# A change to a kernel

A Trainium2 kernel in raw Bass. Each change is traced through the code before it is run; then its result is given, and at the end why.

## The kernel

This version passes the check below. Parts that the changes do not touch are left out, as marked.

~~~python
from contextlib import ExitStack
import numpy as np
import concourse.bass as bass
from concourse import mybir
F32 = mybir.dt.float32
F32R = mybir.dt.float32r
BF16 = mybir.dt.bfloat16
F16 = mybir.dt.float16
I32 = mybir.dt.int32
ALU = mybir.AluOpType
ACT = mybir.ActivationFunctionType
AX = mybir.AxisListType
P = 128
D = 512
KD = D // P
ROWS = 2048
S = 64
CHUNK = 512
TPC = CHUNK // P
NCH = ROWS // CHUNK
NT = ROWS // P
# ... lines 22 to 31 left out
HD = 128
G = H // KVH
NCL = 64
LN_EPS = 1e-5
L0_EPS = 1e-6
L1_EPS = 1e-5
OFF = -3e38
SHARED = KD * G * HD + KD * 2 * HD + G * D + KD * CHUNK
# ... lines 40 to 50 left out
def split_mm(pe, out, a_hi, a_lo, b_hi, b_lo, first, last):
    pe.matmul(out, a_hi, b_hi, start=first, stop=False)
    pe.matmul(out, a_lo, b_hi, start=False, stop=False)
    return pe.matmul(out, a_hi, b_lo, start=False, stop=last)
class Prep:
    def __init__(self, nc, ctx, mem):
        self.m = mem
        sem = lambda n: ctx.enter_context(nc.semaphore(n))
        self.var = sem("ln_var_steps")
        self.rstd, self.shift, self.norm, self.ps = sem("ln_rstd"), sem("ln_shift"), sem("ln_norm"), sem("xT_ps")
        self.hi, self.lo = sem("xT_hi_done"), sem("xT_lo_done")
    def dve_stats(self, dve, p, cn, tiles=range(TPC)):
# ... lines 63 to 75 left out
        dve.tensor_scalar(m.ln_ve[:, :], m.ln_mv[:, :, 1], LN_EPS, ACT_UP ** -2, ALU.add, ALU.mult).then_inc(self.var, 1)
    def pool_rstd(self, pool, p):
        m = self.m
        pool.wait_ge(self.var, 3 * p + 3)
        pool.tensor_tensor(m.ln_rs[:, :], m.ln_ve[:, :], m.neg_half[:, 0:TPC], ALU.pow).then_inc(self.rstd, 1)
        pool.wait_ge(self.rstd, p + 1)
        pool.tensor_tensor(m.ln_sh[:, :], m.ln_nm[:, :], m.ln_rs[:, :], ALU.mult).then_inc(self.shift, 1)
    def dve_norm(self, dve, p, cn):
        m = self.m
        dve.wait_ge(self.rstd, p + 1)
        for t in range(TPC):
            ins = dve.tensor_scalar(m.xln[:, t, :], m.x[:, bass.ts(cn * TPC + t, D)], m.ln_mv[:, t, 0:1],
                                    m.ln_rs[:, t:t + 1], ALU.subtract, ALU.mult)
        ins.then_inc(self.norm, 1)
    def act_norm(self, act, p, cn):
        m = self.m
        act.wait_ge(self.shift, p + 1)
        act.wait_ge(self.ps, p * KD)
        for t in range(TPC):
            ins = act.activation(m.xln[:, t, :], m.x[:, bass.ts(cn * TPC + t, D)], ACT.Identity, bias=m.ln_sh[:, t:t + 1],
                                 scale=m.ln_rs[:, t:t + 1])
        ins.then_inc(self.norm, 1)
    def pe_transpose(self, pe, p, banks, ks=range(KD)):
        m = self.m
        pe.wait_ge(self.norm, p + 1)
        for k in ks:
            for t in range(TPC):
                ins = pe.transpose(banks[k][:, t * P:(t + 1) * P], m.xln[:, t, k * P:(k + 1) * P], m.ident[:, :])
            ins.then_inc(self.ps, 1)
    def act_hi(self, act, p, banks, xT_hi, ks=range(KD)):
        for k in ks:
            act.wait_ge(self.ps, p * KD + k + 1)
            act.copy(xT_hi[:, k, :], banks[k][:, :]).then_inc(self.hi, 1)
    def dve_lo(self, dve, p, banks, xT_hi, xT_lo, ks=range(KD)):
        for k in ks:
            dve.wait_ge(self.hi, p * KD + k + 1)
            dve.tensor_tensor(xT_lo[:, k, :], banks[k][:, :], xT_hi[:, k, :], ALU.subtract).then_inc(self.lo, 1)
    def wait_ready(self, pe, p, k=KD - 1):
        pe.wait_ge(self.lo, p * KD + k + 1)
class Mem:
    pass
def persistent(nc, ctx):
    m = Mem()
    sb = lambda n, s, d=F32: ctx.enter_context(nc.sbuf_tensor(n, s, d))
    m.x = sb("x_res", [P, NT * D])
    m.xT_hi, m.xT_lo = sb("xT_hi", [P, KD, CHUNK], F16), sb("xT_lo", [P, KD, CHUNK], F16)
    m.shared = sb("shared", [P, SHARED])
    m.xln = sb("xln", [P, TPC, D])
    m.ident = sb("ident", [P, P])
    m.ones = sb("ones", [P, 1])
    m.neg_half = sb("neg_half", [P, TPC * G])
    m.ln_st, m.ln_mv = sb("ln_st", [P, TPC, 6]), sb("ln_mv", [P, TPC, 2])
    m.ln_ve, m.ln_rs = sb("ln_ve", [P, TPC]), sb("ln_rs", [P, TPC])
    m.ln_nm, m.ln_sh = sb("ln_nm", [P, TPC]), sb("ln_sh", [P, TPC])
# ... lines 130 to 134 left out
    m.bank = [ctx.enter_context(nc.psum_tensor(f"bank{i}", [P, 512], F32)) for i in range(8)]
    return m
def stage_l0_attention(nc, m, prep, fw, a):
    with ExitStack() as ctx:
        sb = lambda n, s, d=F32: ctx.enter_context(nc.sbuf_tensor("a0_" + n, s, d))
        a0_sems = []
# ... lines 141 to 147 stand in the diff
                 for n in range(2)]
        w_hi = [sb(f"w{n}_hi", [P, KD, D], F32R) for n in "qk"]
        w_lo = [sb(f"w{n}_lo", [P, KD, D], F32R) for n in "qk"]
        w1_raw = [m.shared[:, n * W1P:(n + 1) * W1P] for n in range(2)]
        bq, bk, fnw, wqk = (m.shared[:, 2 * W1P + n * D:2 * W1P + (n + 1) * D] for n in range(4))
        craw = m.shared[:, 2 * W1P + 4 * D:2 * W1P + 6 * D]
        w1_part, w1_pow, w1_scale = sb("w1_part", [P, 4]), sb("w1_pow", [P, 2]), sb("w1_scale", [P, 2])
# ... lines 155 to 183 stand in the diff
        s_wmx, s_wmT, s_w1s = sem("w1_max_steps"), sem("w1_max_ps"), sem("w1_scaled")
        c1_raw = fw.c1_raw[:, :, :].rearrange("p k f -> p (k f)")
# ... lines 186 to 191 stand in the diff
        x_rows, c_rows = a.x.rearrange("(n p) d -> n p d", p=P), a.ctx.rearrange("(n p) d -> n p d", p=P)
        def run(body, tail=None):
            def go(eng):
                body(0, first=True)
                for n in range(1, NT - 2):
                    body(n)
                body(NT - 2, ahead=False)
                body(NT - 1, ahead=False, project=False)
                if tail:
                    tail(NT - 1)
            return go
        @block.sync
        def _(sp):
# ... lines 205 to 219 stand in the diff
            sp.wait_ge(wl_ok, 2 * KD)
            sp.wait_ge(c_zero, 2)
# ... lines 222 to 229 stand in the diff
            pool.memset(m.ident[:, :], 0.0).then_inc(ident_ok, 1)
            pool.memset(m.neg_half[:, :], -0.5).then_inc(half_ok, 1)
            pool.wait_ge(ident_ok, 1)
            pool.affine_select(out=m.ident[:, :], in_=m.ident[:, :], compare_op=ALU.not_equal, fill=1.0, base=0,
                               pattern=[[-1, P]], channel_multiplier=1).then_inc(ident_ok, 1)
            pool.memset(m.ones[:, :], 1.0).then_inc(half_ok, 1)
            pool.memset(fw.c1_raw[:, :, :], 0.0).then_inc(c_zero, 1)
# ... lines 237 to 279 stand in the diff
                pool.wait_ge(cl_ok, 1)
                pool.tensor_tensor(fw.c2st[64:96, :], fw.c2_raw[64:96, :], fw.c2st[64:96, :], ALU.subtract).then_inc(cl_ok, 1)
                pool.wait_ge(cl_ok, 2)
# ... lines 283 to 307 stand in the diff
                act.wait_ge(s_kT, n + 1)
                act.copy(kT_hi[:, :, :], blk(bkT)).then_inc(s_kTh, 1)
            def load_w1(n, p):
# ... lines 311 to 315 left out
            def split_w1(s):
# ... lines 317 to 319 left out
                act.wait_ge(w1_in[p % 2], 16 * (p // 2 + 3))
                act.activation(w1_piece(s), w1_piece(s), ACT.Copy, scale=w1_scale[:, 0:1]).then_inc(s_w1s, 1)
                act.wait_ge(s_w1s, s + 1)
# ... lines 323 to 344 stand in the diff
                    split_w1(SPLIT_AT[n])
                if project and not ahead:
                    act.activation(c1_raw, c1_raw, ACT.Copy, scale=w1_scale[:, 1:2]).then_inc(s_w1s, 1)
# ... lines 348 to 400 stand in the diff
                dve.wait_ge(s_kTh, n + 1)
                dve.tensor_tensor(kT_lo[:, :, :], blk(bkT), kT_hi[:, :, :], ALU.subtract).then_inc(s_kTl, 1)
            def attended(n):
                dve.wait_ge(s_att, n + 1)
                dve.wait_ge(s_rden, n + 1)
                xt = m.x[:, bass.ts(n, D)]
# ... lines 407 to 442 stand in the diff
                    w1_spread()
                if n == 5:
                    w1_scales()
# ... lines 446 to 456 left out
            def w1_scales():
                dve.wait_ge(s_wmT, 1)
                dve.tensor_reduce(w1_top[:, :], b_s[:, 2 * P:4 * P].rearrange("p (w n) -> p w n", w=2), AX.X, ALU.max)\
# ... lines 460 to 468 left out
                dve.tensor_scalar(fw.w1_out[:, :], w1_inv[:, 0:1], 1.0 / ACT_UP, None, ALU.mult).then_inc(s_wmx, 1)
                dve.reciprocal(w1_scale[:, :], w1_inv[:, :]).then_inc(s_wmx, 1)
            dve.memset(off[:, :], OFF).then_inc(off_ok, 1)
# ... lines 472 to 495 stand in the diff
        def _(pe):
            def rows_T(n):
                pe.wait_ge(s_xn, n + 1)
# ... lines 499 to 517 stand in the diff
                    ins = pe.transpose(bqT[:, k * P:(k + 1) * P], qb[:, k * P:(k + 1) * P], m.ident[:, :])
                ins.then_inc(s_qT, 1)
            def k_T(n):
                pe.wait_ge(s_kn, n + 1)
                for k in range(KD):
                    ins = pe.transpose(bkT[:, k * P:(k + 1) * P], kn[:, k * P:(k + 1) * P], m.ident[:, :])
                ins.then_inc(s_kT, 1)
            def attend(n):
                pe.wait_ge(s_pTl, n + 1)
                pe.wait_ge(s_fl, n + 1)
                pe.wait_ge(s_rden, n + 1)
                row = bass.ts(n % RING, D)
# ... lines 530 to 536 stand in the diff
                if n == 6:
                    pe.wait_ge(s_wmx, 8)
                for k in range(KD):
                    ins = split_mm(pe, b_s[:, 0:P], qT_hi[:, k, :], qT_lo[:, k, :], kT_hi[:, k, :], kT_lo[:, k, :],
# ... lines 541 to 543 left out
                    rows_T(n + 2)
                if not first:
# ... lines 546 to 551 stand in the diff
                    for w in range(2):
# ... lines 553 to 566 stand in the diff
            run(body, attend)(pe)
    return a0_sems
# ... lines 569 to 579 left out
def stage_sparse_ffn(nc, m, prep, fw, r, a):
    with ExitStack() as ctx:
        sb = lambda n, s, d=F32: ctx.enter_context(nc.sbuf_tensor("f0_" + n, s, d))
        sem = lambda n: ctx.enter_context(nc.semaphore("f0_" + n))
        bank = m.bank
        i_banks, h_banks, hT_banks, o_banks = bank[0:2], bank[2:4], bank[4:6], bank[6:8]
        low_bank = bank[7]
        prep_banks = [bank[0], bank[1], bank[4], bank[5]]
# ... lines 588 to 602 left out
        raw_in, wh_ok, wl_ok = [sem("raw0_in"), sem("raw1_in")], sem("w2_hi_ok"), sem("w2_ok")
# ... lines 604 to 611 left out
        def _(sp):
            for n in range(NP):
                if n >= 2:
                    sp.wait_ge(wl_ok, n - 1)
# ... lines 616 to 623 left out
        def _(pool):
# ... lines 625 to 633 left out
            def split_w2(n):
                cols = slice(n * PW, (n + 1) * PW)
                pool.wait_ge(wh_ok, n + 1)
                pool.tensor_tensor(w2_lo[:, cols], raw[n % 2], w2_hi[:, cols], ALU.subtract).then_inc(wl_ok, 1)
# ... lines 638 to 653 left out
        def _(act):
            def low_hi(c):
                act.wait_ge(s_low, c + 1)
                act.activation(low[:, :], low_bank[0:RK3, :], ACT.Copy, scale=LOW_DOWN).then_inc(s_lowh, 1)
# ... lines 658 to 662 left out
            def split_w2(n):
                act.wait_ge(raw_in[n % 2], 16 * (n // 2 + 1))
                act.copy(w2_hi[:, n * PW:(n + 1) * PW], raw[n % 2]).then_inc(wh_ok, 1)
# ... lines 666 to 680 left out
        def _(dve):
# ... lines 682 to 703 left out
            def hidden_lo(n, g):
                w = TG[g].stop - TG[g].start
                dve.wait_ge(s_hTh, n * NQ + g + 1)
                dve.tensor_tensor(hT_lo[:, TG[g], :], hT_banks[g % 2][:, 0:w * P].rearrange("p (j s) -> p j s", s=P),
                                  hT_hi[:, TG[g], :], ALU.subtract).then_inc(s_hTl, 1)
            def add_out(n, odd):
                dve.wait_ge(s_o, n + 1)
                xt = m.x[:, bass.ts(n, D)]
                dve.scalar_tensor_tensor(xt, o_banks[odd][:, :], fw.w1_out[:, :], xt, ALU.mult, ALU.add).then_inc(s_x, 1)
            def chunk(c, first=False):
                dve.wait_ge(s_lowh, c + 1)
                dve.scalar_tensor_tensor(low[32:64, :], low_bank[32:64, :], LOW_DOWN, low[32:64, :], ALU.mult,
                                         ALU.subtract).then_inc(s_lowl, 1)
# ... lines 717 to 749 left out
        def _(pe):
# ... lines 751 to 758 left out
            def out_rows(n, g, odd, free=True, split=False):
                pe.wait_ge(s_hTl, n * NQ + g + 1)
                if split:
                    pe.wait_ge(wl_ok, -(-TG[g].stop * D // PW))
# ... lines 763 to 820 left out
def stage_l1_attention_gated_ffn(nc, m, prep, r, a, done_sems):
    p0 = NCH
    with ExitStack() as ctx:
        sb = lambda n, s, d=F32: ctx.enter_context(nc.sbuf_tensor("a1_" + n, s, d))
        sem = lambda n: ctx.enter_context(nc.semaphore("a1_" + n))
        bank = m.bank
        NB = TPC * 2
        q_raw, kv_raw, o_raw = r.q, r.kv, r.o
        craw = [r.c, sb("craw", [P, KD, CHUNK])]
# ... lines 830 to 832 left out
        xT_hi = [m.xT_hi] + [sb(f"xT_hi{c}", [P, KD, CHUNK], F16) for c in range(1, NCH)]
        xT_lo = [m.xT_lo] + [sb(f"xT_lo{c}", [P, KD, CHUNK], F16) for c in range(1, NCH)]
        cT_hi = [sb(f"cT_hi{c}", [P, KD, CHUNK], F16) for c in range(NCH)]
        cT_lo = [sb(f"cT_lo{c}", [P, KD, CHUNK], F16) for c in range(NCH)]
        qT_hi, qT_lo = sb("qT_hi", [P, 2, NB, P], F16), sb("qT_lo", [P, 2, NB, P], F16)
        q2 = sb("q2", [P, 2, NB, P])
        v_hi, v_lo = ([sb(f"v_{w}{e}", [P, TPC, HD], F16) for e in range(2)] for w in ("hi", "lo"))
        kn = sb("kn", [P, TPC, HD])
# ... lines 841 to 846 left out
        kss, kve, krs = sb("kss", [P, TPC]), sb("kve", [P, TPC]), sb("krs", [P, TPC])
        qss, qve, qrs = sb("qss", [P, TPC * G]), sb("qve", [P, TPC * G]), sb("qrs", [P, TPC * G])
# ... lines 849 to 854 left out
        wqk = sb("wqk", [P, 1])
# ... lines 856 to 860 left out
        woh_ok, wol_ok, s_cTh, s_cTl = sem("wo_hi_ok"), sem("wo_ok"), sem("cT_hi_ok"), sem("cT_ok")
        s_kv, s_kvact, s_vl, s_kve, s_krs, s_kn = (sem("kv_ps"), sem("kv_act"), sem("v_ok"), sem("kve_ok"),
                                                   sem("krs_ok"), sem("kn_ok"))
        s_kT, s_kTh, s_kTl = sem("kT_ps"), sem("kT_hi_ok"), sem("kT_ok")
        s_q, s_qact, s_ql, s_qss, s_qve, s_qrs = (sem("q_ps"), sem("q_act"), sem("q_ok"), sem("qss_ps"),
                                                  sem("qve_ok"), sem("qrs_ok"))
# ... lines 867 to 886 left out
        bias, col_sel = craw[0][:, 0, :], craw[0][:, 1, :]
# ... lines 888 to 900 left out
        gw_in, cent_in, const_in, out_in = gsem("w_in"), gsem("cent_in"), gsem("const_in"), gsem("out_written")
# ... lines 902 to 916 left out
        prep_banks = [bank[2], bank[3], bank[0], bank[1]]
# ... lines 918 to 929 left out
        def _(sp):
            sp.dma_start(craw[1][:, :, :], a.ctxT[1]).then_inc(c_in[1], 16)
            sp.dma_start(mask[0:S, :], a.mask).then_inc(mask_in, 16)
            sp.dma_start(mask[S:P, :], a.mask).then_inc(mask_in, 16)
            sp.wait_ge(s_cTl, 1)
            sp.dma_start(craw[0][:, :, :], a.ctxT[2]).then_inc(c_in[0], 16)
# ... lines 936 to 941 left out
            sp.wait_ge(s_cTl, 2)
            sp.dma_start(craw[1][:, :, :], a.ctxT[3]).then_inc(c_in[1], 16)
            sp.wait_ge(s_cTl, 3)
            sp.dma_start(bias, a.l1_b.partition_broadcast(P)).then_inc(const_in, 16)
            sp.wait_ge(s_cTl, 4)
# ... lines 947 to 957 left out
            for n in range(NT):
                sp.wait_ge(s_out, n + 1)
                sp.dma_start(out_tiles[n], m.x[:, bass.ts(n, D)]).then_inc(out_in, 16)
            sp.wait_ge(out_in, 16 * NT)
        @block.gpsimd
        def _(pool):
            def add_mask(i, u):
                pool.wait_ge(s_sc, i * 2 + u + 1)
                pool.tensor_tensor(blocks(prob[u][:, :]), blocks(prob[u][:, :]),
                                   mask[:, :].unsqueeze(1).broadcast_to([P, NB, S]), ALU.add).then_inc(s_mk, 1)
            def normalise(i, u):
                pool.wait_ge(s_rden, i * 2 + u + 1)
                pool.tensor_tensor(blocks(prob[u][:, :]), blocks(prob[u][:, :]),
                                   rden[:, u * NB:(u + 1) * NB].unsqueeze(2).broadcast_to([P, NB, S]),
                                   ALU.mult).then_inc(s_p, 1)
            def roots(n):
                pool.wait_ge(s_kve, n + 1)
                pool.tensor_tensor(krs[:, :], kve[:, :], m.neg_half[:, 0:TPC], ALU.pow).then_inc(s_krs, 1)
                pool.wait_ge(s_qve, n + 1)
                pool.tensor_tensor(qrs[:, :], qve[:, :], m.neg_half[:, :], ALU.pow).then_inc(s_qrs, 1)
# ... lines 978 to 996 left out
            for n in range(NT):
                xt = m.x[:, bass.ts(n, D)]
                pool.wait_ge(s_t, n + 1)
                pool.wait_ge(s_b, n + 1)
                pool.tensor_tensor(xt, xt, gated[n % TPC], ALU.add).then_inc(s_out, 1)
        @block.scalar
        def _(act):
            def split_q(n):
                act.wait_ge(s_ws, n * 5 + 5)
                act.activation(wq_hi[:, :, :], q_raw, ACT.Copy, scale=wscale[:, 0:1]).then_inc(wqh_ok, 1)
# ... lines 1007 to 1012 left out
            def split_o(n):
                act.wait_ge(s_x, n * NCH * TPC + 1)
                act.activation(wo_hi[:, :, :], o_raw, ACT.Copy, scale=wscale[:, 3:4]).then_inc(woh_ok, 1)
            def split_ctx(c):
                act.wait_ge(s_cs, c * 5)
                act.activation(cT_hi[c][:, :, :], craw[c % 2][:, :, :], ACT.Copy, scale=cscale[:, c:c + 1]).then_inc(s_cTh, 1)
# ... lines 1019 to 1022 left out
            def keys_values(n, b, e):
# ... lines 1024 to 1026 left out
                for u in range(2):
                    ins = act.activation(kn[:, 2 * b + u, :], kv[:, u, 0:HD], ACT.Square, scale=KV_DOWN,
                                         accum_out=kss[:, 2 * b + u:2 * b + u + 1])
# ... lines 1030 to 1042 left out
            def gated_exps(c):
# ... lines 1044 to 1046 left out
                for t in range(TPC):
                    col = slice(c * TPC + t, c * TPC + t + 1)
                    ins = act.activation(ex[c % 2][:, t, :], logits_of(c)[:, t, :], ACT.Exp, scale=logit_inv[:, :],
                                         bias=gnm10[:, col], accum_out=gden[:, col])
# ... lines 1051 to 1125 left out
        def _(dve):
# ... lines 1127 to 1200 left out
            def add_out(c, i, t):
                dve.wait_ge(s_o, i * TPC + t + 1)
                xt = m.x[:, bass.ts(c * TPC + t, D)]
# ... lines 1204 to 1223 left out
            def key_squares(c, n):
                dve.tensor_scalar(kve[:, :], kss[:, :], 1.0 / HD, keps[:, c:c + 1], ALU.mult, ALU.add).then_inc(s_kve, 1)
# ... lines 1226 to 1282 left out
            def gated_split():
                dve.wait_ge(gwh_ok, 1)
                dve.scalar_tensor_tensor(gw_lo, gw_raw[:, :, :], gscale[:, 0:1], gw_hi, ALU.mult, ALU.subtract).then_inc(gwl_ok, 1)
                dve.wait_ge(gwh_ok, 2)
                dve.scalar_tensor_tensor(cent_lo, cent_raw, gscale[:, 1:2], cent_hi, ALU.mult, ALU.subtract).then_inc(gwl_ok, 1)
# ... lines 1288 to 1317 left out
            def gated_rows(n):
                _, _, dn = dense_tile(n)
                xt = m.x[:, bass.ts(n, D)]
# ... lines 1321 to 1325 left out
                dve.scalar_tensor_tensor(xt, bias, row_sel[:, n:n + 1], xt, ALU.mult, ALU.add).then_inc(s_b, 1)
            def body(c, g, fresh=False, ahead=True, more=True):
                i = g * NCH + c
                prepare = fresh and c < NCH - 2
                dve.wait_ge(s_qrs, i + 1)
# ... lines 1331 to 1441 left out
            for k in range(KD):
                dve.wait_ge(wqh_ok, k + 1)
                dve.scalar_tensor_tensor(wq_lo[:, k, :], q_raw[:, k, :], wscale[:, 0:1], wq_hi[:, k, :], ALU.mult,
                                         ALU.subtract).then_inc(wql_ok if k == KD - 1 else wq0_ok, 1)
# ... lines 1446 to 1452 left out
            dve.wait_ge(s_cTh, 1)
            dve.scalar_tensor_tensor(cT_lo[0][:, :, :], craw[0][:, :, :], wscale[:, 4:5], cT_hi[0][:, :, :], ALU.mult,
                                     ALU.subtract).then_inc(s_cTl, 1)
# ... lines 1456 to 1479 left out
            dve.tensor_tensor(bias, bias, col_sel, ALU.mult).then_inc(s_colsel, 1)
# ... lines 1481 to 1484 left out
        def _(pe):
# ... lines 1486 to 1490 left out
            def query(c, n, j, weights=None, fresh=None, first=False):
# ... lines 1492 to 1506 left out
                ins.then_inc(s_q, 1)
# ... lines 1508 to 1520 left out
            def query_squares_T(n, t, first=False):
# ... lines 1522 to 1527 left out
                ins.then_inc(s_qss, 1)
            def keys_T(n):
                pe.wait_ge(s_kn, n + 1)
# ... lines 1531 to 1533 left out
            def scores(i, u):
                if u == 0:
                    pe.wait_ge(s_kTl, i + 1)
                    pe.wait_ge(s_ql, (i + 1) * G)
                    pe.wait_ge(s_qve, i + 1)
# ... lines 1539 to 1590 left out
            def body(c, g, fresh=False, ahead=True, more=True):
# ... lines 1592 to 1597 left out
                if fresh:
                    pe.wait_ge(s_cm, (c + 1) * 2)
                    pe.transpose(cmax_bank[:, 0:P], cmax_b[:, :], m.ident[:, :]).then_inc(s_cmT, 1)
# ... lines 1601 to 1629 left out
                if more:
                    if fresh:
                        pe.wait_ge(s_cTl, c + 2)
# ... lines 1633 to 1657 left out
            pe.wait_ge(s_cTl, 1)
# ... lines 1659 to 1681 left out
def network(nc, a):
    with ExitStack() as ctx:
        m = persistent(nc, ctx)
        prep = Prep(nc, ctx, m)
        r = Mem()
        cut = [0, KD * G * HD, KD * (G + 2) * HD, KD * (G + 2) * HD + G * D, SHARED]
        r.q, r.kv, r.o, r.c = (m.shared[:, lo:hi].rearrange("p (k f) -> p k f", k=KD) for lo, hi in zip(cut, cut[1:]))
# ... lines 1689 to 1699 left out
def kernel(**inputs):
    import concourse.bacc as bacc
    from concourse.bass_utils import run_bass_kernel_spmd
    given = {n: np.asarray(v) for n, v in inputs.items()}
    def blocks(w, *lead):
        return w.reshape(*lead, -1, P, w.shape[-1]).swapaxes(-3, -2)
    ctx_rows = given["ctx_4096"].reshape(ROWS, D)
    wk = given["L1_xattn_Wk"].T.reshape(D, KVH, HD)
    wv = given["L1_xattn_Wv"].T.reshape(D, KVH, HD)
    laid = {
        "x": given["x"].reshape(ROWS, D),
# ... lines 1711 to 1716 stand in the diff
        "l0_bk": given["L0_xattn_Wk_b"],
        "l0_fnw": given["L0_xattn_fn_w"],
        "l0_qnw": given["L0_xattn_qn_w"],
        "l0_knw": given["L0_xattn_kn_w"],
        "c1": blocks(given["L0_ffn_c1_w"].T),
        "c2": given["L0_ffn_c2_w"].T,
        "w1": blocks(given["L0_ffn_w1"].T).reshape(P, KD * INTER),
        "w2": blocks(given["L0_ffn_w2t"]).reshape(P, NI * D),
        "l1_wq": blocks(given["L1_xattn_Wq"].T.reshape(D, KVH, G * HD).swapaxes(0, 1), KVH),
        "l1_wkv": blocks(np.concatenate([wk, wv], axis=2).swapaxes(0, 1), KVH),
        "l1_wo": blocks(given["L1_xattn_Wo"].T.reshape(KVH, G * HD, D), KVH),
        "l1_qnw": given["L1_xattn_q_norm_w"].reshape(HD, 1),
        "l1_knw": given["L1_xattn_k_norm_w"].reshape(HD, 1),
        "l1_w": blocks(given["L1_ffn_weight"].T),
        "l1_b": given["L1_ffn_bias"],
        "cent": blocks(given["L1_ffn_centroids"].T),
        "assign": given["L1_ffn_assignments"],
# ... lines 1734 to 1744 left out
~~~

## The check

Each version is built for the chip and then run in the instruction-level simulator with its race detector on. The run must end, and the outputs must be finite and agree with the reference within bounds. A version can fail by a data race, a semaphore race, a deadlock, NaN or inf, wrong values, a read of memory that it has not written, or a refusal by the build. The simulator fills memory that was never written with NaN and refuses most reads of bytes that still belong to an earlier tile. The race detector takes semaphore waits and drains, with what follows from them, as order. Queue order serves between TensorE's matmuls and transposes, except in the row-tile case below; on another engine it does not order a compute instruction's write after an earlier compute instruction's read, whatever the distance. It also counts as data races, when nothing orders them, two engines on one PSUM bank and 32-partition quadrant, reads included; two matmuls from different row tiles of one tiling mode into one bank and quadrant; and two Pool instructions in which different Q7 cores both read or both write the same 16 partitions, the cores being counted from each operand's start partition. A wait on an engine's compute instruction covers its earlier compute instructions. Most reads of SBUF or PSUM bytes last written under another tensor's name are refused, padding included.

## Change 1, to the kernel above

~~~diff
--- before.py
+++ after.py
@@ -141,7 +141,7 @@
         def sem(n):
             a0_sems.append(nc.alloc_semaphore("a0_" + n))
             return a0_sems[-1]
-        bq_bank, bk_bank, bxT, bcT, bqT, bkT, b_s, b_att = m.bank
+        bq_bank, bk_bank, bxT, b_prep, bqT, bkT, b_s, b_att = m.bank
         b_pT = b_s[:, P:2 * P]
         RING = 4
         w_raw = [m.x[:, (NT - 8 + 4 * n) * D:(NT - 4 + 4 * n) * D].rearrange("p (k f) -> p k f", k=KD)
@@ -155,29 +155,34 @@
         w1_max, w1_top, w1_inv = sb("w1_max", [P, 2]), sb("w1_top", [P, 2]), sb("w1_inv", [P, 2])
         off = sb("off", [P, P])
         xT4_hi, xT4_lo = sb("xT_hi", [P, KD, CHUNK], F32R), sb("xT_lo", [P, KD, CHUNK], F32R)
-        xn, cw, f, kn = (m.xln[:, n, :] for n in range(4))
+        xn, cw, kn = (sb(n, [P, D]) for n in ("xn", "cw", "kn"))
+        cT_raw = [sb(f"cT_raw{e}", [P, KD, P]) for e in range(2)]
+        fnw_T = sb("fnw_T", [P, KD])
         f_hi, f_lo = sb("f_hi", [P, RING * D], F32R), sb("f_lo", [P, RING * D], F32R)
         xT_hi, cT_hi, qT_hi, kT_hi = (xT4_hi[:, :, n * P:(n + 1) * P] for n in range(4))
         xT_lo, cT_lo, qT_lo, kT_lo = (xT4_lo[:, :, n * P:(n + 1) * P] for n in range(4))
-        qb, kb, qnw, sq = sb("qb", [P, D]), sb("kb", [P, D]), sb("qnw", [P, D]), sb("sq", [P, D])
+        qb, kb, qnw = sb("qb", [P, D]), sb("kb", [P, D]), kn
+        sq = m.shared[:, SHARED - D:SHARED]
         prob = sb("prob", [P, P])
         pT_hi, pT_lo = sb("pT_hi", [P, P], F32R), sb("pT_lo", [P, P], F32R)
         st, mv, ve, rs = sb("ln_st", [P, 6]), sb("ln_mv", [P, 2]), sb("ln_ve", [P, 1]), sb("ln_rs", [P, 1])
-        css, cve, crs = sb("css", [P, 1]), sb("cve", [P, 1]), sb("crs", [P, 1])
-        qkss, qkve, qkrs = sb("qkss", [P, 2]), sb("qkve", [P, 2]), sb("qkrs", [P, 2])
-        qrs = sb("qrs", [P, 1])
+        nm, sh = sb("ln_nm", [P, 1]), sb("ln_sh", [P, 1])
+        css, cve, crs4 = sb("css", [P, 1]), sb("cve", [P, 1]), sb("crs", [P, RING])
+        crs = lambda n: crs4[:, n % RING:n % RING + 1]
+        kss, kve, krs = sb("kss", [P, 1]), sb("kve", [P, 1]), sb("krs", [P, 1])
+        qss, qve, qrs = sb("qss", [P, 1]), sb("qve", [P, 1]), sb("qrs", [P, 1])
         nmx, den, rden = sb("nmx", [P, 1]), sb("den", [P, 1]), sb("rden", [P, 1])
         const_in, fnw_in, w_in, xc_in, w1_in = sem("const_in"), sem("fnw_in"), [sem("wq_in"), sem("wk_in")], sem("xc_in"), [sem("w1_in0"), sem("w1_in1")]
         ident_ok, off_ok, half_ok = sem("ident_steps"), sem("off_ok"), sem("half_ok")
         c_zero, c_in, ch_ok, cl_ok = sem("c_zero"), sem("c_in"), sem("c_hi_ok"), sem("c_ok")
         wh_ok, wl_ok, wqk_ok, w1h_ok, w1l_ok = sem("w_hi_ok"), sem("w_lo_ok"), sem("wqk_ok"), sem("w1_hi_ok"), sem("w1_ok")
-        s_ve, s_rs, s_xn = sem("ln_var_steps"), sem("ln_rs_ok"), sem("xn_ok")
+        s_ve, s_rs, s_sh, s_xn = sem("ln_var_steps"), sem("ln_rs_ok"), sem("ln_shift_ok"), sem("xn_ok")
         s_css, s_cve, s_crs, s_cw, s_f, s_fl = (sem("css_ok"), sem("cve_ok"), sem("crs_ok"), sem("cw_ok"), sem("f_ok"),
                                                 sem("f_lo_ok"))
-        s_xT, s_cT, s_xTh, s_cTh, s_cTl = sem("xT_ps"), sem("cT_ps"), sem("xT_hi_ok"), sem("cT_hi_ok"), sem("xcT_ok")
-        s_q, s_k, s_qb, s_kb, s_ss, s_qkve, s_qkrs, s_kn = (
-            sem("q_ps"), sem("k_ps"), sem("qb_ok"), sem("kb_ok"), sem("qkss_ok"), sem("qkve_ok"), sem("qkrs_ok"),
-            sem("kn_ok"))
+        s_xT, s_xTh, s_xTl, s_cTh, s_cTl = sem("xT_ps"), sem("xT_hi_ok"), sem("xT_ok"), sem("cT_hi_ok"), sem("cT_ok")
+        s_q, s_k, s_qb, s_kb = sem("q_ps"), sem("k_ps"), sem("qb_ok"), sem("kb_ok")
+        s_kss, s_kve, s_krs, s_kn, s_qss, s_qve, s_qrs = (sem("kss_ok"), sem("kve_ok"), sem("krs_ok"), sem("kn_ok"),
+                                                          sem("qss_ok"), sem("qve_ok"), sem("qrs_ok"))
         s_qT, s_kT, s_qTh, s_kTh, s_kTl = sem("qT_ps"), sem("kT_ps"), sem("qT_hi_ok"), sem("kT_hi_ok"), sem("qkT_ok")
         s_s, s_nmx, s_p, s_rden = sem("s_ps"), sem("scores_max_steps"), sem("prob_ok"), sem("rden_ok")
         s_pT, s_pTh, s_pTl, s_att, s_x = sem("pT_ps"), sem("pT_hi_ok"), sem("pT_ok"), sem("att_ps"), sem("x_ok")
@@ -186,6 +191,9 @@
         block = ctx.enter_context(nc.Block())
         MAX_AT = {n: n - 1 for n in range(1, 5)}
         SPLIT_AT = {n: n - 6 for n in range(6, 14)}
+        PREP_AT = NT - 6
+        PREP_K = {NT - 4 + k: k for k in range(KD)}
+        prep_banks = [b_prep] * KD
         LOAD_AT = {2: 2, 3: 3, 4: 0, 5: 1, 8: 2, 10: 3}
         w1_piece = lambda s: w1_raw[(s // 2) % 2][:, (s % 2) * (W1P // 2):(s % 2 + 1) * (W1P // 2)]
         blk = lambda bank: bank[:, :].rearrange("p (k s) -> p k s", k=KD)
@@ -205,15 +213,17 @@
             def load(n):
                 sp.dma_start(m.x[:, bass.ts(n, D)], x_rows[n]).then_inc(xc_in, 16)
                 sp.dma_start(craw[:, bass.ts(n % 2, D)], c_rows[n]).then_inc(xc_in, 16)
+                sp.dma_start(cT_raw[n % 2][:, :, :], a.l0_ctxT[n]).then_inc(xc_in, 16)
             load(0)
             sp.dma_start(fnw, a.l0_fnw.partition_broadcast(P)).then_inc(fnw_in, 16)
+            sp.dma_start(fnw_T[:, :], a.l0_fnwT).then_inc(fnw_in, 16)
+            sp.dma_start(w_raw[1], a.l0_wk).then_inc(w_in[1], 16)
             sp.dma_start(w_raw[0], a.l0_wq).then_inc(w_in[0], 16)
-            sp.dma_start(w_raw[1], a.l0_wk).then_inc(w_in[1], 16)
             sp.dma_start(bq, a.l0_bq.partition_broadcast(P)).then_inc(const_in, 16)
             sp.dma_start(bk, a.l0_bk.partition_broadcast(P)).then_inc(const_in, 16)
             sp.dma_start(qnw[:, :], a.l0_qnw.partition_broadcast(P)).then_inc(const_in, 16)
             sp.dma_start(wqk, a.l0_knw.partition_broadcast(P)).then_inc(const_in, 16)
-            sp.wait_ge(xc_in, 32)
+            sp.wait_ge(xc_in, 48)
             load(1)
             for n in range(2):
                 sp.dma_start(w1_raw[n], a.w1[:, n * W1P:(n + 1) * W1P]).then_inc(w1_in[n], 16)
@@ -222,8 +232,10 @@
             for n in range(3):
                 sp.dma_start(fw.c1_raw[:, :, 32 * n:32 * n + RANK], a.c1).then_inc(c_in, 16)
                 sp.dma_start(fw.c2_raw[32 * n:32 * n + RANK, :], a.c2).then_inc(c_in, 16)
-            with sp.Fori(2, NT) as n:
-                sp.wait_ge(s_f, n * 2)
+            for n in range(2, NT):
+                sp.wait_ge(s_f, (n - 1) * 2)
+                sp.wait_ge(s_cw, n - 1)
+                sp.wait_ge(s_cTl, n - 1)
                 load(n)
         @block.gpsimd
         def _(pool):
@@ -237,43 +249,65 @@
             pool.memset(fw.c2_raw[0:RK3, :], 0.0).then_inc(c_zero, 1)
             pool.wait_ge(half_ok, 2)
             pool.wait_ge(c_zero, 2)
-            pool.wait_ge(fnw_in, 16)
-            def normalise(n):
-                pool.wait_ge(xc_in, (n + 1) * 32)
-                pool.tensor_tensor(cw, craw[:, bass.ts(n % 2, D)], fnw, ALU.mult).then_inc(s_cw, 1)
+            pool.wait_ge(fnw_in, 32)
+            def weigh(n):
+                pool.wait_ge(xc_in, (n + 1) * 48)
+                if n:
+                    pool.wait_ge(s_fl, n)
+                pool.tensor_tensor(cw[:, :], craw[:, bass.ts(n % 2, D)], fnw, ALU.mult).then_inc(s_cw, 1)
+            def roots(n):
                 pool.wait_ge(s_ve, n * 3 + 3)
                 pool.tensor_tensor(rs[:, :], ve[:, :], m.neg_half[:, 0:1], ALU.pow).then_inc(s_rs, 1)
+                pool.wait_ge(s_rs, n + 1)
+                pool.tensor_tensor(sh[:, :], nm[:, :], rs[:, :], ALU.mult).then_inc(s_sh, 1)
                 pool.wait_ge(s_cve, n + 1)
-                pool.tensor_tensor(crs[:, :], cve[:, :], m.neg_half[:, 0:1], ALU.pow).then_inc(s_crs, 1)
+                pool.tensor_tensor(crs(n), cve[:, :], m.neg_half[:, 0:1], ALU.pow).then_inc(s_crs, 1)
             def features_lo(n):
                 pool.wait_ge(s_f, n * 2 + 2)
-                pool.tensor_tensor(f_lo[:, bass.ts(n % RING, D)], f, f_hi[:, bass.ts(n % RING, D)],
+                pool.tensor_tensor(f_lo[:, bass.ts(n % RING, D)], cw[:, :], f_hi[:, bass.ts(n % RING, D)],
                                    ALU.subtract).then_inc(s_fl, 1)
-            def project_qk(n):
-                pool.wait_ge(s_qkve, n + 1)
-                pool.tensor_tensor(qkrs[:, :], qkve[:, :], m.neg_half[:, 0:2], ALU.pow).then_inc(s_qkrs, 1)
+            def features_T(n):
+                pool.wait_ge(s_cTh, n + 1)
+                pool.tensor_tensor(cT_lo[:, :, :], cT_raw[n % 2][:, :, :], cT_hi[:, :, :], ALU.subtract).then_inc(s_cTl, 1)
+            def key_root(n):
+                pool.wait_ge(s_kve, n + 1)
+                pool.tensor_tensor(krs[:, :], kve[:, :], m.neg_half[:, 0:1], ALU.pow).then_inc(s_krs, 1)
+            def query_root(n):
+                pool.wait_ge(s_qve, n + 1)
+                pool.tensor_tensor(qrs[:, :], qve[:, :], m.neg_half[:, 0:1], ALU.pow).then_inc(s_qrs, 1)
             def body(n, first=False, ahead=True, project=True):
                 if ahead:
-                    normalise(n + 2)
+                    roots(n + 2)
+                if project:
+                    key_root(n + 1)
+                if ahead:
+                    features_lo(n + 2)
+                    features_T(n + 2)
+                if n == PREP_AT:
+                    prep.pool_rstd(pool, 0)
                 if n - 1 in SPLIT_AT:
                     split_w1(SPLIT_AT[n - 1])
                 if project:
-                    project_qk(n + 1)
-                if ahead:
-                    features_lo(n + 2)
-                elif project:
-                    prep.pool_rstd(pool, 0)
-                else:
+                    query_root(n + 1)
+                if n < NT - 3:
+                    weigh(n + 3)
+                if not project:
                     split_c1_c2()
             def split_w1(s):
                 cols = bass.ts(s, W1P // 2)
                 pool.wait_ge(w1h_ok, s + 1)
                 pool.tensor_tensor(fw.w1_lo[:, cols], w1_piece(s), fw.w1_hi[:, cols], ALU.subtract).then_inc(w1l_ok, 1)
-            normalise(0)
+            weigh(0)
+            roots(0)
+            features_T(0)
             features_lo(0)
-            normalise(1)
+            weigh(1)
+            roots(1)
             features_lo(1)
-            project_qk(0)
+            features_T(1)
+            key_root(0)
+            query_root(0)
+            weigh(2)
             def split_c1_c2():
                 pool.wait_ge(ch_ok, 2)
                 pool.tensor_tensor(fw.c1_lo[:, :, :], fw.c1_raw[:, :, :], fw.c1_hi[:, :, :], ALU.subtract).then_inc(cl_ok, 1)
@@ -283,25 +317,33 @@
             run(body)(pool)
         @block.scalar
         def _(act):
+            def squares_c(n):
+                act.wait_ge(xc_in, (n + 1) * 48)
+                act.activation(sq, craw[:, bass.ts(n % 2, D)], ACT.Square, accum_out=css[:, :]).then_inc(s_css, 1)
             def normalise(n):
-                act.wait_ge(xc_in, (n + 1) * 32)
-                act.activation(sq[:, :], craw[:, bass.ts(n % 2, D)], ACT.Square, accum_out=css[:, :]).then_inc(s_css, 1)
+                act.wait_ge(s_sh, n + 1)
+                act.activation(xn[:, :], m.x[:, bass.ts(n, D)], ACT.Identity, bias=sh[:, :], scale=rs[:, :]).then_inc(s_xn, 1)
+            def features(n):
                 act.wait_ge(s_cw, n + 1)
                 act.wait_ge(s_crs, n + 1)
-                act.activation(f, cw, ACT.Copy, scale=crs[:, :]).then_inc(s_f, 1)
-            def features_hi(n):
-                act.activation(f_hi[:, bass.ts(n % RING, D)], cw, ACT.Copy, scale=crs[:, :]).then_inc(s_f, 1)
+                if n >= RING:
+                    act.wait_ge(s_att, n - RING + 1)
+                act.activation(f_hi[:, bass.ts(n % RING, D)], cw[:, :], ACT.Copy, scale=crs(n)).then_inc(s_f, 1)
+                act.activation(cw[:, :], cw[:, :], ACT.Copy, scale=crs(n)).then_inc(s_f, 1)
             def rows_T(n):
                 act.wait_ge(s_xT, n + 1)
                 act.copy(xT_hi[:, :, :], blk(bxT)).then_inc(s_xTh, 1)
             def features_T(n):
-                act.wait_ge(s_cT, n + 1)
-                act.copy(cT_hi[:, :, :], blk(bcT)).then_inc(s_cTh, 1)
-            def squares(n):
+                act.wait_ge(xc_in, (n + 1) * 48)
+                if n:
+                    act.wait_ge(s_k, n)
+                act.copy(cT_hi[:, :, :], cT_raw[n % 2][:, :, :]).then_inc(s_cTh, 1)
+            def key_squares(n):
+                act.wait_ge(s_kb, n + 1)
+                act.activation(sq, kb[:, :], ACT.Square, accum_out=kss[:, :]).then_inc(s_kss, 1)
+            def query_squares(n):
                 act.wait_ge(s_qb, n + 1)
-                act.activation(qnw[:, :], qb[:, :], ACT.Square, accum_out=qkss[:, 0:1])
-                act.wait_ge(s_kb, n + 1)
-                act.activation(sq[:, :], kb[:, :], ACT.Square, accum_out=qkss[:, 1:2]).then_inc(s_ss, 1)
+                act.activation(sq, qb[:, :], ACT.Square, accum_out=qss[:, :]).then_inc(s_qss, 1)
             def qk_T(n):
                 act.wait_ge(s_qT, n + 1)
                 act.copy(qT_hi[:, :, :], blk(bqT)).then_inc(s_qTh, 1)
@@ -323,22 +365,27 @@
                 act.copy(fw.w1_hi[:, bass.ts(s, W1P // 2)], w1_piece(s)).then_inc(w1h_ok, 1)
             def body(n, first=False, ahead=True, project=True):
                 if ahead:
+                    squares_c(n + 2)
                     normalise(n + 2)
                 if project:
-                    squares(n + 1)
+                    key_squares(n + 1)
                 if ahead:
-                    features_hi(n + 2)
+                    features(n + 2)
+                    features_T(n + 2)
+                if n == PREP_AT + 1:
+                    prep.act_norm(act, 0, 0)
+                if project:
+                    query_squares(n + 1)
+                if ahead:
                     rows_T(n + 2)
                 act.wait_ge(s_nmx, n * 2 + 2)
                 act.activation(prob[:, :], prob[:, :], ACT.Exp, bias=nmx[:, :], accum_out=den[:, :]).then_inc(s_p, 1)
-                if ahead:
-                    features_T(n + 2)
                 if project:
                     qk_T(n + 1)
                 act.wait_ge(s_pT, n + 1)
                 act.copy(pT_hi[:, :], b_pT).then_inc(s_pTh, 1)
-                if not project:
-                    prep.act_hi(act, 0, m.bank[2:6], m.xT_hi)
+                if n in PREP_K:
+                    prep.act_hi(act, 0, prep_banks, m.xT_hi, [PREP_K[n]])
                 if n in LOAD_AT:
                     load_w1(n, LOAD_AT[n])
                 if n in SPLIT_AT:
@@ -348,53 +395,60 @@
                     act.wait_ge(s_w1s, 9)
                     act.copy(fw.c1_hi[:, :, :], fw.c1_raw[:, :, :]).then_inc(ch_ok, 1)
                     act.copy(fw.c2st[:, :], fw.c2_raw[0:RK3, :]).then_inc(ch_ok, 1)
+            squares_c(0)
+            features_T(0)
             normalise(0)
-            features_hi(0)
+            act.wait_ge(w_in[1], 16)
+            act.wait_ge(fnw_in, 32)
+            for k in range(KD):
+                act.activation(w_hi[1][:, k, :], w_raw[1][:, k, :], ACT.Copy, scale=fnw_T[:, k:k + 1]).then_inc(wh_ok, 1)
             rows_T(0)
-            features_T(0)
-            for n in range(2):
-                act.wait_ge(w_in[n], 16)
-                for k in range(KD):
-                    act.copy(w_hi[n][:, k, :], w_raw[n][:, k, :]).then_inc(wh_ok, 1)
+            act.wait_ge(w_in[0], 16)
+            for k in range(KD):
+                act.copy(w_hi[0][:, k, :], w_raw[0][:, k, :]).then_inc(wh_ok, 1)
+            features(0)
+            squares_c(1)
             normalise(1)
-            features_hi(1)
-            squares(0)
+            key_squares(0)
+            features(1)
+            features_T(1)
+            query_squares(0)
             rows_T(1)
-            features_T(1)
             qk_T(0)
             run(body)(act)
         @block.vector
         def _(dve):
-            def normalise(n):
+            def statistics(n):
                 xt = m.x[:, bass.ts(n, D)]
-                dve.wait_ge(xc_in, (n + 1) * 32)
+                dve.wait_ge(xc_in, (n + 1) * 48)
                 dve.bn_stats(st[:, :], xt).then_inc(s_ve, 1)
                 dve.wait_ge(s_ve, n * 3 + 1)
                 dve.memset(ve[:, :], LN_EPS)
                 dve.bn_aggr(mv[:, :], st[:, :]).then_inc(s_ve, 1)
                 dve.wait_ge(s_ve, n * 3 + 2)
+                dve.tensor_scalar(nm[:, :], mv[:, 0:1], -1.0, None, ALU.mult)
                 dve.tensor_scalar(ve[:, :], mv[:, 1:2], LN_EPS, None, ALU.add).then_inc(s_ve, 1)
                 dve.wait_ge(s_css, n + 1)
                 dve.tensor_scalar(cve[:, :], css[:, :], 1.0 / D, L0_EPS, ALU.mult, ALU.add).then_inc(s_cve, 1)
-                dve.wait_ge(s_rs, n + 1)
-                dve.tensor_scalar(xn, xt, mv[:, 0:1], rs[:, :], ALU.subtract, ALU.mult).then_inc(s_xn, 1)
             def rows_T(n):
                 dve.wait_ge(s_xTh, n + 1)
-                dve.tensor_tensor(xT_lo[:, :, :], blk(bxT), xT_hi[:, :, :], ALU.subtract).then_inc(s_cTl, 1)
-            def features_T(n):
-                dve.wait_ge(s_cTh, n + 1)
-                dve.tensor_tensor(cT_lo[:, :, :], blk(bcT), cT_hi[:, :, :], ALU.subtract).then_inc(s_cTl, 1)
-            def biases(n):
+                dve.tensor_tensor(xT_lo[:, :, :], blk(bxT), xT_hi[:, :, :], ALU.subtract).then_inc(s_xTl, 1)
+            def key_bias(n):
+                dve.wait_ge(s_k, n + 1)
+                dve.wait_ge(s_crs, n + 1)
+                dve.scalar_tensor_tensor(kb[:, :], bk_bank[:, :], crs(n), bk, ALU.mult, ALU.add).then_inc(s_kb, 1)
+            def key_mean(n):
+                dve.wait_ge(s_kss, n + 1)
+                dve.tensor_scalar(kve[:, :], kss[:, :], D * L0_EPS, None, ALU.add).then_inc(s_kve, 1)
+            def query_bias(n):
                 dve.wait_ge(s_q, n + 1)
                 dve.tensor_tensor(qb[:, :], bq_bank[:, :], bq, ALU.add).then_inc(s_qb, 1)
-                dve.wait_ge(s_k, n + 1)
-                dve.tensor_tensor(kb[:, :], bk_bank[:, :], bk, ALU.add).then_inc(s_kb, 1)
-            def mean_squares(n):
-                dve.wait_ge(s_ss, n + 1)
-                dve.tensor_scalar(qkve[:, :], qkss[:, :], D * L0_EPS, None, ALU.add).then_inc(s_qkve, 1)
+            def query_mean(n):
+                dve.wait_ge(s_qss, n + 1)
+                dve.tensor_scalar(qve[:, :], qss[:, :], D * L0_EPS, None, ALU.add).then_inc(s_qve, 1)
             def scale_keys(n):
-                dve.wait_ge(s_qkrs, n + 1)
-                dve.scalar_tensor_tensor(kn, kb[:, :], qkrs[:, 1:2], wqk, ALU.mult, ALU.mult).then_inc(s_kn, 1)
+                dve.wait_ge(s_krs, n + 1)
+                dve.scalar_tensor_tensor(kn[:, :], kb[:, :], krs[:, :], wqk, ALU.mult, ALU.mult).then_inc(s_kn, 1)
             def qk_T(n):
                 dve.wait_ge(s_qTh, n + 1)
                 dve.tensor_tensor(qT_lo[:, :, :], blk(bqT), qT_hi[:, :, :], ALU.subtract)
@@ -407,36 +461,34 @@
                 dve.scalar_tensor_tensor(xt, b_att[:, :], rden[:, :], xt, ALU.mult, ALU.add).then_inc(s_x, 1)
             def body(n, first=False, ahead=True, project=True):
                 if ahead:
-                    normalise(n + 2)
+                    statistics(n + 2)
                 if project:
-                    biases(n + 1)
+                    key_bias(n + 1)
+                    key_mean(n + 1)
+                    scale_keys(n + 1)
+                    query_bias(n + 1)
                 dve.wait_ge(s_s, n + 1)
+                dve.wait_ge(s_qrs, n + 1)
                 dve.scalar_tensor_tensor(prob[:, :], b_s[:, 0:P], qrs[:, :], off[:, :], ALU.mult, ALU.add).then_inc(s_nmx, 1)
-                if project:
-                    mean_squares(n + 1)
                 dve.wait_ge(s_nmx, n * 2 + 1)
                 dve.tensor_reduce(nmx[:, :], prob[:, :], AX.X, ALU.max, negate=True).then_inc(s_nmx, 1)
                 if project:
-                    scale_keys(n + 1)
-                else:
-                    prep.dve_norm(dve, 0, 0)
+                    query_mean(n + 1)
                 if ahead:
                     rows_T(n + 2)
-                    features_T(n + 2)
                 if not first:
                     attended(n - 1)
                     dve.wait_ge(s_x, n)
                 dve.wait_ge(s_p, n + 1)
                 dve.reciprocal(rden[:, :], den[:, :]).then_inc(s_rden, 1)
                 if project:
-                    dve.tensor_copy(qrs[:, :], qkrs[:, 0:1])
                     qk_T(n + 1)
                 dve.wait_ge(s_pTh, n + 1)
                 dve.tensor_tensor(pT_lo[:, :], b_pT, pT_hi[:, :], ALU.subtract).then_inc(s_pTl, 1)
-                if not project:
-                    prep.dve_lo(dve, 0, m.bank[2:6], m.xT_hi, m.xT_lo)
-                elif not ahead:
+                if n == PREP_AT:
                     prep.dve_stats(dve, 0, 0)
+                if n in PREP_K:
+                    prep.dve_lo(dve, 0, prep_banks, m.xT_hi, m.xT_lo, [PREP_K[n]])
                 if n in MAX_AT:
                     w1_largest(MAX_AT[n])
                 if n == 4:
@@ -472,24 +524,27 @@
             dve.wait_ge(off_ok, 1)
             dve.memset(off[0:S, 0:S], 0.0)
             dve.memset(off[S:P, S:P], 0.0).then_inc(off_ok, 1)
-            normalise(0)
+            statistics(0)
+            dve.wait_ge(w_in[1], 16)
+            for k in range(KD):
+                dve.wait_ge(wh_ok, k + 1)
+                dve.scalar_tensor_tensor(w_lo[1][:, k, :], w_raw[1][:, k, :], fnw_T[:, k:k + 1], w_hi[1][:, k, :],
+                                         ALU.mult, ALU.subtract).then_inc(wl_ok, 1)
             rows_T(0)
-            features_T(0)
-            for n in range(2):
-                for k in range(KD):
-                    dve.wait_ge(wh_ok, n * KD + k + 1)
-                    dve.tensor_tensor(w_lo[n][:, k, :], w_raw[n][:, k, :], w_hi[n][:, k, :], ALU.subtract).then_inc(wl_ok, 1)
-            normalise(1)
+            for k in range(KD):
+                dve.wait_ge(wh_ok, KD + k + 1)
+                dve.tensor_tensor(w_lo[0][:, k, :], w_raw[0][:, k, :], w_hi[0][:, k, :], ALU.subtract).then_inc(wl_ok, 1)
+            statistics(1)
             dve.wait_ge(const_in, 64)
             dve.scalar_tensor_tensor(wqk, qnw[:, :], float(D) ** 0.5, wqk, ALU.mult, ALU.mult).then_inc(wqk_ok, 1)
             dve.wait_ge(wqk_ok, 1)
             dve.wait_ge(off_ok, 2)
-            biases(0)
-            mean_squares(0)
+            key_bias(0)
+            key_mean(0)
+            scale_keys(0)
+            query_bias(0)
+            query_mean(0)
             rows_T(1)
-            scale_keys(0)
-            features_T(1)
-            dve.tensor_copy(qrs[:, :], qkrs[:, 0:1])
             qk_T(0)
             run(body, attended)(dve)
         @block.tensor
@@ -499,19 +554,22 @@
                 for k in range(KD):
                     ins = pe.transpose(bxT[:, k * P:(k + 1) * P], xn[:, k * P:(k + 1) * P], m.ident[:, :])
                 ins.then_inc(s_xT, 1)
-                pe.wait_ge(s_f, n * 2 + 1)
+            def project_k(n, first=False):
+                pe.wait_ge(s_cTl, n + 1)
                 for k in range(KD):
-                    ins = pe.transpose(bcT[:, k * P:(k + 1) * P], f[:, k * P:(k + 1) * P], m.ident[:, :])
-                ins.then_inc(s_cT, 1)
-            def project_qk(n, first=False):
-                for bank, hi, lo, w, s in ((bq_bank, xT_hi, xT_lo, 0, s_q), (bk_bank, cT_hi, cT_lo, 1, s_k)):
-                    pe.wait_ge(s_cTl, n * 2 + w + 1)
-                    for k in range(KD):
-                        if first:
-                            pe.wait_ge(wl_ok, w * KD + k + 1)
-                        ins = split_mm(pe, bank[:, :], hi[:, k, :], lo[:, k, :], w_hi[w][:, k, :], w_lo[w][:, k, :],
-                                       k == 0, k == KD - 1)
-                    ins.then_inc(s, 1)
+                    if first:
+                        pe.wait_ge(wl_ok, k + 1)
+                    ins = split_mm(pe, bk_bank[:, :], cT_hi[:, k, :], cT_lo[:, k, :], w_hi[1][:, k, :], w_lo[1][:, k, :],
+                                   k == 0, k == KD - 1)
+                ins.then_inc(s_k, 1)
+            def project_q(n, first=False):
+                pe.wait_ge(s_xTl, n + 1)
+                for k in range(KD):
+                    if first:
+                        pe.wait_ge(wl_ok, KD + k + 1)
+                    ins = split_mm(pe, bq_bank[:, :], xT_hi[:, k, :], xT_lo[:, k, :], w_hi[0][:, k, :], w_lo[0][:, k, :],
+                                   k == 0, k == KD - 1)
+                ins.then_inc(s_q, 1)
             def q_T(n):
                 pe.wait_ge(s_qb, n + 1)
                 for k in range(KD):
@@ -530,7 +588,8 @@
                 split_mm(pe, b_att[:, :], pT_hi[:, :], pT_lo[:, :], f_hi[:, row], f_lo[:, row], True, True).then_inc(s_att, 1)
             def body(n, first=False, ahead=True, project=True):
                 if project:
-                    project_qk(n + 1)
+                    project_k(n + 1)
+                    project_q(n + 1)
                 pe.wait_ge(s_kTl, n + 1)
                 if not first:
                     pe.wait_ge(s_pTl, n)
@@ -546,6 +605,11 @@
                     attend(n - 1)
                 if project:
                     q_T(n + 1)
+                    k_T(n + 1)
+                if n in PREP_K:
+                    if PREP_K[n]:
+                        pe.wait_ge(prep.lo, PREP_K[n])
+                    prep.pe_transpose(pe, 0, prep_banks, [PREP_K[n]])
                 pe.wait_ge(s_p, n + 1)
                 if n == 5:
                     pe.wait_ge(s_wmx, 7)
@@ -553,14 +617,11 @@
                         ins = pe.transpose(b_s[:, (2 + w) * P:(3 + w) * P], m.wmax_b[:, w, :], m.ident[:, :])
                     ins.then_inc(s_wmT, 1)
                 pe.transpose(b_pT, prob[:, :], m.ident[:, :]).then_inc(s_pT, 1)
-                if project:
-                    k_T(n + 1)
-                else:
-                    prep.pe_transpose(pe, 0, m.bank[2:6])
             pe.wait_ge(ident_ok, 2)
             pe.wait_ge(half_ok, 2)
             rows_T(0)
-            project_qk(0, first=True)
+            project_k(0, first=True)
+            project_q(0, first=True)
             rows_T(1)
             q_T(0)
             k_T(0)
@@ -1711,6 +1772,8 @@
         "ctx": ctx_rows,
         "ctxT": ctx_rows.reshape(NCH, CHUNK, KD, P).transpose(0, 3, 2, 1),
         "mask": given["mask_1x1xSxS2_ff0"].reshape(S, S),
+        "l0_ctxT": ctx_rows.reshape(NT, P, KD, P).transpose(0, 3, 2, 1),
+        "l0_fnwT": given["L0_xattn_fn_w"].reshape(KD, P).T,
         "l0_wq": blocks(given["L0_xattn_Wq_w"].T),
         "l0_wk": blocks(given["L0_xattn_Wk_w"].T),
         "l0_bq": given["L0_xattn_Wq_b"],
~~~

### Trace

1. The hunks in order.
   - Banks: `bcT` (bank 3) becomes `b_prep`.
   - Buffers: `xn, cw, kn` leave `m.xln` for buffers of their own. `f` goes, `cT_raw` (two slots) and `fnw_T` arrive, `qnw` aliases `kn`, `sq` becomes the tail of `m.shared`, and `crs4` has four columns. Semaphores are renamed and split.
   - Constants: `PREP_AT` = 10, `PREP_K` = {12:0, 13:1, 14:2, 15:3}, `prep_banks` is bank 3 four times.
   - SP: three loads per tile on `xc_in`, a reordered weight load, and new waits before `load(n)`.
   - Pool: `weigh`, `roots`, `features_T`, split roots for keys and queries, and an earlier `pool_rstd`.
   - ACT: `squares_c`, `normalise` of x, a merged `features`, a `features_T` that reads SBUF, and `act_norm`/`act_hi` spread over trips.
   - DVE: `statistics`, `key_bias` scaled by `crs`, split means, and prep spread over trips.
   - PE: `project_k` and `project_q`, `k_T` moved, prep transposes at 12 to 15.
   - Host: `l0_ctxT`, `l0_fnwT`.

2. Algebra of the key path. `cT_raw` is the raw transposed context. `w_hi[1]` is the key weight times `fnw_T[:, k]`, and its residue uses the same scalar with `ALU.subtract`. `kb = bank * crs(n) + bk` restores the row scale. `l0_fnwT` is `reshape(KD, P).T`, so column k holds the weights of block k. `l0_ctxT[n]` is [feature in block, block, row], which suits `cT_raw` [P, KD, P]. The values agree.

3. Does moving `k_T` and the weights disturb `wl_ok`? DVE now counts w_lo[1] as 1 to 4 and w_lo[0] as 5 to 8. PE waits `k + 1` for keys and `KD + k + 1` for queries. ACT `wh_ok` has the same order. Closed.

4. `qnw` aliases `kn`. The DMA fills it under `const_in`, DVE waits 64, reads it into `wqk` and waits `wqk_ok` 1. `scale_keys(0)` writes `kn` after that wait. Closed.

5. `sq` at the tail of `m.shared`. `craw` ends at 2·W1P + 6·D. The lines giving W1P and H are left out, so whether the last D columns are spare cannot be settled here.

6. Prep at trips 10 to 15. DVE `dve_stats` ends trip 10, after `attended(9)`, so x tiles 0 to 3 are final. Pool `pool_rstd` in trip 10 waits for `var` 3. Does DVE trip 10 need anything Pool does later? It needs `s_qrs` 11 (`query_root(10)`, Pool trip 9) and `s_krs` 12 (`key_root(11)`, earlier in Pool trip 10). ACT trip 10 needs `s_cw` 13 from `weigh(12)` in Pool trip 9. No cycle.
   ACT `act_norm` in trip 11 waits `shift` 1 and writes `m.xln`, which nothing else in this stage now uses.
   PE at 12 waits `norm` 1. At 13, 14 and 15 it waits `prep.lo` 1, 2 and 3, which follow DVE's last read of bank 3. ACT's read precedes DVE's through `hi`. Closed, with totals of 4 as before.

7. The feature ring. `features(n)` for n ≥ 4 waits `s_att` n−3, so at n=4 it waits for `attend(0)` before slot 0 is rewritten. At ACT trip 2, `attend(0)` was issued in PE trip 1, so this can be met. Closed.

8. `cw` across engines. `weigh(n)` waits `s_fl` n, Pool's own last read of `cw`, which itself waited `s_f` 2n. For n=1 that covers both ACT accesses of tile 0. Closed between Pool and ACT.

9. `cw` inside ACT. The new pair is `act.activation(f_hi[...], cw[:, :], ACT.Copy, scale=crs(n)).then_inc(s_f, 1)` followed at once by `act.activation(cw[:, :], cw[:, :], ACT.Copy, scale=crs(n)).then_inc(s_f, 1)`.
   - The first reads all 512 columns of `cw`. The second writes the same columns.
   - Is there a wait between them? The `s_cw`, `s_crs` and `s_att` waits all stand before the first, and none on `s_f` follows it.
   - ACT's strict FIFO, which the Trainium skill's page "ScalarE: Activation LUTs" does not extend to completion, does not serve here. The check states that outside TensorE, queue order does not order a write after an earlier read, at any distance.
   - The old code wrote a separate `f` and left `cw` alone, so it had no such pair.
   - At n=0 the two instructions are adjacent, and so on every tile. This is an unordered write after read.

10. `xc_in` counts. `load(1)` waits for 48. `load(2)` waits `s_f` 2, `s_cw` 1, `s_cTl` 1 and, earlier, `wl_ok` 8. All come from tile 0 or the weights: ACT runs `features(0)` before `squares_c(1)`, Pool runs `features_T(0)` before `weigh(1)`, and DVE finishes w_lo before `statistics(1)`. So `load(2)` can be issued while `load(1)` is in flight.
    A wait for 96 could then be met by parts of both. The Trainium skill's page "DMA: Bandwidth & Descriptors" warns that two in-flight DMAs sharing one semaphore can satisfy a wait before the earlier one has landed. The old wait `s_f` ≥ 4 at n=2 excluded this, since it required tile 1's features. This is a second fault, a semaphore race.

11. Order of the two. `load(2)` is issued only once `s_f` is 2, and that value needs the second activation of step 9 at n=0 to finish. The unordered write on `cw` has therefore already happened before any increment of `load(2)` can exist.

12. Remaining DVE places. `nm` is rewritten by `statistics(1)` after `rows_T(0)`, whose `s_xTh` wait follows ACT's `xn`, which waited for `s_sh`; Pool's read of `nm` is over. `kss` and `qss` are read by DVE before ACT's next write, through the `krs` and `kn` chains and the wait for `s_qb`. No further fault appears.

13. Forecast. Two faults stand: the in-place rescale of `cw` right behind a reader on ACT, present on every tile and every schedule, and the shared `xc_in` count, which arises only afterwards. The first to be met should be the data race on `cw` in `features(0)`. The uncertainty is that the semaphore race might be reported first, and the unseen W1P leaves a smaller doubt about `sq`.

Verdict before the run: it fails with a data race (chance of passing: 5 in 100).

### Result

The version failed with a semaphore race.

~~~text
SemaphoreRace: SP (I-80) increments semaphore 118:a0_xc_in from 96 to 112 and is not ordered after DVE (I-994)'s wait for it >= 96, which can be met by SP (I-64) (incremented it to 64), SP (I-65) (incremented it to 80), SP (I-66) (incremented it to 96) and also by SP (I-65) (incremented it to 80), SP (I-66) (incremented it to 96) and this update: on hardware the wait may pass after either.
~~~

## Trying a fix

Step 10 found this: I-65 and I-66 belong to `load(1)`, I-80 to `load(2)`, and DVE I-994 likely to `statistics(1)`. SP needs its own wait for `n * 48`, which orders every load after the counted increments. Step 9's unordered `cw` pair gets a wait too.

~~~diff
--- before.py
+++ after.py
@@ -235,4 +235,5 @@
             for n in range(2, NT):
                 sp.wait_ge(s_f, (n - 1) * 2)
+                sp.wait_ge(xc_in, n * 48)
                 sp.wait_ge(s_cw, n - 1)
                 sp.wait_ge(s_cTl, n - 1)
@@ -330,4 +331,5 @@
                     act.wait_ge(s_att, n - RING + 1)
                 act.activation(f_hi[:, bass.ts(n % RING, D)], cw[:, :], ACT.Copy, scale=crs(n)).then_inc(s_f, 1)
+                act.wait_ge(s_f, n * 2 + 1)
                 act.activation(cw[:, :], cw[:, :], ACT.Copy, scale=crs(n)).then_inc(s_f, 1)
             def rows_T(n):
~~~

Before `load(n)` SP now sees all 48n increments of tiles 0 to n-1, so no later increment can stand in for one that DVE, ACT or Pool counts. No cycle arises, since earlier loads never depend on later ones. The `s_f` wait is met by the activation in front of it. Remaining risks are the tail `sq`, whose writes by `query_squares(0)` and `squares_c(2)` have no wait between them that orders the two, and unseen sizes. Chance of passing: 77 in 100.

The patched version failed with a data race.

~~~text
RaceCondition: Single-core race (core 0)
WRITE(shared) without proper synchronization with prior op WRITE(shared) which is Activation instruction #21, but this WRITE is only synchronized with Activation instructions through #20.
Prior Instruction I-526 : ACT Activation wait:S[a0_qb_ok]>=1 out=[dt.float32@shared_set+6656:[[7168, 128], [1, 512]], dt.float32@a0_qss_set:[[1, 128], [1, 1]]] in=[dt.float32@a0_qb_set:[[512, 128], [1, 512]], 0, 1, 0] func=ActivationFunctionType.Square  update:S[a0_qss_ok]++1
Current Instruction I-534 : ACT Activation wait:S[a0_xc_in]>=144 out=[dt.float32@shared_set+6656:[[7168, 128], [1, 512]], dt.float32@a0_css_set:[[1, 128], [1, 1]]] in=[dt.float32@shared_set+5632:[[7168, 128], [1, 512]], 0, 1, 0] func=ActivationFunctionType.Square  update:S[a0_css_ok]++1
~~~

### A second try, on top of the first

The first fault is gone; another that it hid shows. I-526 waits `s_qb` 1, writes `sq` and raises `s_qss`: it is `query_squares(0)`. I-534 waits `xc_in` 144 = 3 · 48: `squares_c(2)` in trip 0, writing the same 512 columns at 6656. Between them ACT takes waits for `s_xT` 2, `s_qT` 1 and `s_kT` 1, and `load(2)` rests on tile 0; none needs `s_qss` 1. The change set this off by using `sq` for the query squares, which went to `qnw`, and putting the context squares right behind the prologue. Later trips are ordered by `s_pT`, whose transpose waits for an Exp issued after the query squares. The other pairs on `sq` go through `s_css` or `s_kss`. The repair is a wait for `s_qss` in `squares_c`, which serves the pair in every trip.

~~~diff
--- before.py
+++ after.py
@@ -321,4 +321,6 @@
             def squares_c(n):
                 act.wait_ge(xc_in, (n + 1) * 48)
+                if n >= 2:
+                    act.wait_ge(s_qss, n - 1)
                 act.activation(sq, craw[:, bass.ts(n % 2, D)], ACT.Square, accum_out=css[:, :]).then_inc(s_css, 1)
             def normalise(n):
~~~

`squares_c(n)` with n ≥ 2 comes after `query_squares(n - 2)`, the (n-1)th increment of `s_qss`, so the count is met by an earlier ACT instruction and cannot deadlock. The next increment is issued by ACT after the wait. The message also shows `sq` starting where `craw` ends, 5632 + 1024 = 6656, and ending at 7168, so it overlaps neither. A later race that these two stopped runs never reached remains the main doubt. Chance of passing: 81 in 100.

The patched version passed the check.

The pass confirms that ordering every `load(n)` after `load(n - 1)` and the query squares before `squares_c` cures both reported faults; it was not run on a chip. The first gives up overlap between successive loads. From n=3 the `s_qss` wait repeats `s_pT`'s order, and the `cw` wait was not tested alone. Two corrections to the second try: "`load(2)` rests on tile 0" leaves out its new wait for `load(1)`, and the change did not put the context squares right behind the prologue. They already opened trip 0 as the first instruction of `normalise(2)`. What is new is that the query squares write `sq` and raise a semaphore of their own, `s_qss`, whose chain reaches ACT only after `squares_c(2)`.

## Why change 1 failed

An increment that could stand in for one that a wait counted must be ordered after that wait or after the increments it counted. Before the change `s_f` ≥ 4 at n=2 gave this through `s_crs` 2 and `s_cve` 2, so through DVE's own wait for tile 1. A chip is exposed too: `bn_stats` could read a stale tile 1.

For `sq`, the second of two ACT writes must be ordered after the first by a wait, directly or through other engines, or by a drain. Formerly `s_ss`, through `s_kn` and `s_kT`, led back to ACT.

The trace in hindsight. Step 10 found the first fault with the right counts. Steps 11 and 13 ranked the `cw` pair of step 9 above it. Step 11's ordering is right, and it speaks against that rank: `load(2)` needs both activations of `features(0)` finished, yet the first run named `xc_in` and not `cw`. The detector accepted the pair, which the stated rule does not explain. The patched version carries a wait there.

Step 9 also cited the wrong page. ACT's strict FIFO is stated on the Trainium skill's page "TensorE: Matmul & The Clock Gate".

Step 12's "No further fault appears" and step 13's "Two faults stand" passed over `sq`. Step 5 asked only whether its place was spare; who writes it, and in what order, was never traced. The change gave three kinds of squares one scratch buffer, and each pair of successive writes had to be followed, the step from the prologue into trip 0 included.

To carry over. When a change rewrites the waits before a load that shares one counting semaphore with the previous load, check that they prove the previous load has fully landed, not only that the slot being overwritten is free. When it merges scratch buffers, trace the order of every pair of successive accesses of which at least one is a write, the step from the prologue into the loop included.
